# First full kernel: layer norm, gated recurrent scan and routed top-2 expert network in raw per-engine streams with hand-placed semaphores

A Trainium2 kernel in raw Bass, reviewed for correctness before it was run.

## The reference

~~~python
import numpy as np
import jax
import jax.numpy as jnp
def _softmax(x, axis=-1):
    return jax.nn.softmax(x, axis=axis)
def _gelu(x):
    return jax.nn.gelu(x, approximate=True)
def _silu(x):
    return jax.nn.silu(x)
def _sigmoid(x):
    return jax.nn.sigmoid(x)
def _layernorm(x, axis=-1, eps=1e-05):
    m = jnp.mean(x, axis=axis, keepdims=True)
    v = jnp.var(x, axis=axis, keepdims=True)
    return (x - m) / jnp.sqrt(v + eps)
def _scatter_add(tgt, idx, src, axis=0):
    return tgt.at[idx].add(src)
def _segment_sum(src, seg, n):
    return jax.ops.segment_sum(src, seg, n)
kernel_name = 'mk_prb_d1_jaxref_r8_fab4a4'
def setup_inputs(seed: int=0):
    np.random.seed(seed)
    _w = jnp.asarray
    def _L0_attn_setup():
        import jax, jax.numpy as jnp
        import numpy as np
        EPS = 1e-08
        GROUPS = 128
        def log_g(x):
            return jnp.where(x >= 0, jnp.log(jax.nn.relu(x) + 0.5 + EPS), -jax.nn.softplus(-x) + EPS)
        def grouped_linear(x, W):
            B, S, D = x.shape
            G = W.shape[0]
            xg = x.reshape(B, S, G, D // G)
            y = jnp.einsum('bsgi,goi->bsgo', xg, W)
            return y.reshape(B, S, -1)
        def parallel_scan_log(log_coeffs, log_values):
            a_star = jnp.cumsum(log_coeffs + EPS, axis=1)
            log_h0_plus_b_star = jax.lax.cumlogsumexp(log_values - a_star, axis=1)
            return jnp.exp(a_star + log_h0_plus_b_star)
        key = jax.random.key(seed)
        k_x, k_f, k_i, k_h = jax.random.split(key, 4)
        B, S, D, H = (4, 1024, 128, 128)
        din_g, dout_g = (D // GROUPS, H // GROUPS)
        fan_in = din_g
        bound = 1.0 / np.sqrt(fan_in)
        x_t = jax.random.normal(k_x, (B, S, D), dtype=jnp.float32)
        Wf = jax.random.uniform(k_f, (GROUPS, dout_g, din_g), jnp.float32, -bound, bound)
        Wi = jax.random.uniform(k_i, (GROUPS, dout_g, din_g), jnp.float32, -bound, bound)
        Wh = jax.random.uniform(k_h, (GROUPS, dout_g, din_g), jnp.float32, -bound, bound)
        return {'x_t': x_t, 'Wf': Wf, 'Wi': Wi, 'Wh': Wh}
    _L0_attn_in = _L0_attn_setup()
    def _L0_ffn_setup():
        import jax, jax.numpy as jnp
        import numpy as np
        TOP_K = 2
        key = jax.random.key(seed)
        ks = jax.random.split(key, 5)
        B, T, D, F, E = (4, 256, 128, 512, 8)
        s = 0.02
        return {'x': jax.random.normal(ks[0], (B, T, D), jnp.float32), 'gate_w': jax.random.normal(ks[1], (D, E), jnp.float32) * s, 'w1': jax.random.normal(ks[2], (E, D, F), jnp.float32) * s, 'w3': jax.random.normal(ks[3], (E, D, F), jnp.float32) * s, 'w2': jax.random.normal(ks[4], (E, F, D), jnp.float32) * s}
    _L0_ffn_in = _L0_ffn_setup()
    _d = {'L0_attn_x_t': _L0_attn_in['x_t'], 'L0_attn_Wf': _L0_attn_in['Wf'], 'L0_attn_Wi': _L0_attn_in['Wi'], 'L0_attn_Wh': _L0_attn_in['Wh'], 'L0_ffn_gate_w': _L0_ffn_in['gate_w'], 'L0_ffn_w1': _L0_ffn_in['w1'], 'L0_ffn_w3': _L0_ffn_in['w3'], 'L0_ffn_w2': _L0_ffn_in['w2']}
    _x0 = _d['L0_attn_x_t']
    _d['L0_attn_x_t'] = jax.random.normal(jax.random.fold_in(jax.random.key(seed), 1), (8, 256, 128), dtype=_x0.dtype)
    del _x0
    return _d
def reference(L0_attn_x_t, L0_attn_Wf, L0_attn_Wi, L0_attn_Wh, L0_ffn_gate_w, L0_ffn_w1, L0_ffn_w3, L0_ffn_w2):
    def _L0_attn_ref(x_t, Wf, Wi, Wh):
        import jax, jax.numpy as jnp
        import numpy as np
        EPS = 1e-08
        GROUPS = 128
        def log_g(x):
            return jnp.where(x >= 0, jnp.log(jax.nn.relu(x) + 0.5 + EPS), -jax.nn.softplus(-x) + EPS)
        def grouped_linear(x, W):
            B, S, D = x.shape
            G = W.shape[0]
            xg = x.reshape(B, S, G, D // G)
            y = jnp.einsum('bsgi,goi->bsgo', xg, W)
            return y.reshape(B, S, -1)
        def parallel_scan_log(log_coeffs, log_values):
            a_star = jnp.cumsum(log_coeffs + EPS, axis=1)
            log_h0_plus_b_star = jax.lax.cumlogsumexp(log_values - a_star, axis=1)
            return jnp.exp(a_star + log_h0_plus_b_star)
        f_gate = grouped_linear(x_t, Wf)
        i_gate = grouped_linear(x_t, Wi)
        hidden = grouped_linear(x_t, Wh)
        diff = jax.nn.softplus(-f_gate) - jax.nn.softplus(-i_gate)
        log_f = -jax.nn.softplus(diff)
        log_i = -jax.nn.softplus(-diff)
        log_values = log_i + log_g(hidden)
        h_t = parallel_scan_log(log_f, log_values)
        return h_t
    def _L0_ffn_ref(x, gate_w, w1, w3, w2):
        import jax, jax.numpy as jnp
        import numpy as np
        TOP_K = 2
        logits = jnp.einsum('btd,de->bte', x, gate_w)
        probs = jax.nn.softmax(logits, axis=-1)
        expert_weights, expert_indices = jax.lax.top_k(probs, TOP_K)
        expert_weights = expert_weights / expert_weights.sum(-1, keepdims=True)
        E = w1.shape[0]
        out = jnp.zeros_like(x)
        for i in range(E):
            wi = jnp.where(expert_indices == i, expert_weights, 0.0).sum(-1)
            h = jax.nn.silu(jnp.einsum('btd,df->btf', x, w1[i])) * jnp.einsum('btd,df->btf', x, w3[i])
            out = out + jnp.einsum('btf,fd->btd', h, w2[i]) * wi[..., None]
        return out
    x = L0_attn_x_t
    xn = _layernorm(x, axis=-1)
    x = x + _L0_attn_ref(xn, L0_attn_Wf, L0_attn_Wi, L0_attn_Wh) + _L0_ffn_ref(xn, L0_ffn_gate_w, L0_ffn_w1, L0_ffn_w3, L0_ffn_w2)
    return x
_drawn_inputs = setup_inputs
def setup_inputs(seed=0):
    import zlib
    import numpy as np
    out = dict(_drawn_inputs(seed))
    spreads = {}
    factors = {'L0_ffn_gate_w': 8.0,
     'L0_ffn_w1': 8.0,
     'L0_ffn_w3': 8.0,
     'L0_ffn_w2': 8.0,
     'L0_attn_Wf': 6.197,
     'L0_attn_Wi': 5.353}
    for name, (base, spread) in spreads.items():
        noise = np.random.default_rng([zlib.crc32(name.encode()), seed]).standard_normal(out[name].shape)
        drawn = base * np.exp(spread * noise) if base else spread * noise
        out[name] = jnp.asarray(drawn.astype(out[name].dtype))
    for name, factor in factors.items():
        out[name] = (out[name] * factor).astype(out[name].dtype)
    return out
~~~

## The kernel

A first version; none has passed the check yet.

The kernel computes a layer norm, a minGRU-style recurrence as a direct linear scan per channel, and a top-2 mixture of experts, and adds the recurrence and the experts to the residual. Tokens are ranked per expert on chip and packed into 39 blocks of 128 slots, each block belonging to one expert. One-hot matmuls invert the slot map, and indirect DMAs gather the inputs and scatter the results. The block loop is software-pipelined over four engines with four-deep rings, a short unrolled head and tail, and counted loops whose semaphore targets come from the loop register.

~~~python
from contextlib import ExitStack
import concourse.bass as bass
from concourse import mybir
ALU = mybir.AluOpType
ACT = mybir.ActivationFunctionType
AX = mybir.AxisListType
F32 = mybir.dt.float32
F16 = mybir.dt.float16
BF16 = mybir.dt.bfloat16
I32 = mybir.dt.int32
P = 128
TOP_K = 2
LN_EPS = 1e-5
LOOP = 4
LAG = 6
def bcast(ap, pattern, offset=0):
    return bass.AP(ap.tensor, ap.offset + offset, [list(ap.ap[0])] + pattern)
def mixed_layer(nc, x, Wf, Wi, Wh, gate_w, w1, w3, w2, out):
    B, S, D = x.shape
    E, _, F = w1.shape
    T = B * S
    NT = T // P
    FC = F // P
    NSET = TOP_K * NT
    NB = T * TOP_K // P + E - 1
    GROUPS = NB // LOOP
    assert D == P and T <= 2 ** 11 and LAG < 2 * LOOP < NB
    HALF = NT // 2
    x_rows = x.rearrange("b (h p) d -> p (b h) d", p=P)
    out_rows = out.rearrange("b (h p) d -> p (b h) d", p=P)
    xn_rows = nc.dram_tensor("xn_rows", [T, D], F32).ap()
    y_rows = nc.dram_tensor("y_rows", [(TOP_K * NT + NB) * P, D], F32).ap()
    with ExitStack() as ctx:
        def sb(name, shape, dt=F32):
            return ctx.enter_context(nc.sbuf_tensor(name, shape, dt))
        def sem(name):
            return ctx.enter_context(nc.semaphore(name))
        w1_sb = sb("w1_sb", [P, E * F])
        w3_sb = sb("w3_sb", [P, E * F])
        w2_sb = sb("w2_sb", [P, E * FC * D])
        gate_sb = sb("gate_sb", [P, E])
        wf_col = sb("wf_col", [P, 1])
        wi_col = sb("wi_col", [P, 1])
        wh_col = sb("wh_col", [P, 1])
        ident = sb("ident", [P, P])
        before = sb("before", [P, P], BF16)
        ones = sb("ones", [P, P], BF16)
        lower_expert = sb("lower_expert", [P, E, E])
        choice_no = sb("choice_no", [P, TOP_K])
        block_edge = sb("block_edge", [P, NT])
        block_no = sb("block_no", [P, NB])
        slot_no = sb("slot_no", [P, P])
        token_no1 = sb("token_no1", [P, NT])
        dump_row = sb("dump_row", [P, NB])
        keep_going = sb("keep_going", [P, E, NT])
        xs = sb("xs", [P, NT, D])
        xc = sb("xc", [P, NT, D])
        xsq = sb("xsq", [P, NT, D])
        xn = sb("xn", [P, NT, D])
        mean = sb("mean", [P, NT])
        var = sb("var", [P, NT])
        root = sb("root", [P, NT])
        newton = sb("newton", [P, NT])
        rstd = sb("rstd", [P, NT])
        logits = sb("logits", [P, NT, E])
        beats = sb("beats", [P, NT, E, E])
        ties = sb("ties", [P, NT, E, E])
        rank = sb("rank", [P, NT, E])
        chosen = sb("chosen", [P, NT, E], BF16)
        is_choice = sb("is_choice", [P, TOP_K, NT, E])
        top_logit = sb("top_logit", [P, TOP_K, NT])
        picked = sb("picked", [P, TOP_K, NT, E])
        share = sb("share", [P, TOP_K, NT])
        gap = sb("gap", [P, NT])
        gap_exp = sb("gap_exp", [P, NT])
        gap_sum = sb("gap_sum", [P, NT])
        count = sb("count", [P, E])
        over_edge = sb("over_edge", [P, E, NT])
        blocks = sb("blocks", [P, E])
        blocks_end = sb("blocks_end", [P, E])
        first_block = sb("first_block", [P, E])
        run_add = sb("run_add", [P, E, NT])
        tile_base = sb("tile_base", [P, E, NT])
        slot_of = sb("slot_of", [P, NT, E])
        slot = sb("slot", [P, NSET])
        slot_i = sb("slot_i", [P, NSET], I32)
        slot_block = sb("slot_block", [P, NSET], I32)
        slot_row = sb("slot_row", [P, NSET], I32)
        in_row = sb("in_row", [P, NSET, P], F16)
        in_block = sb("in_block", [P, NSET, NB], F16)
        inv1 = sb("inv1", [P, TOP_K, NB])
        second = sb("second", [P, NB])
        any1 = sb("any1", [P, NB])
        empty = sb("empty", [P, NB])
        source = sb("source", [P, NB])
        dest_a = sb("dest_a", [P, NB])
        dest_b = sb("dest_b", [P, NB])
        index = sb("index", [P, NB, 2], I32)
        passed = sb("passed", [1, NB, E])
        expert_f = sb("expert_f", [1, NB])
        expert_at = sb("expert_at", [1, NB], I32)
        base = sb("base", [P, NT, D])
        xnT = sb("xnT", [P, T])
        f_gate = sb("f_gate", [P, T])
        i_gate = sb("i_gate", [P, T])
        f_ln = sb("f_ln", [P, T])
        i_ln = sb("i_ln", [P, T])
        hid = sb("hid", [P, T])
        xg = sb("xg", [P, LOOP, D])
        xgT = sb("xgT", [P, LOOP, P])
        silu = sb("silu", [P, LOOP, F])
        hb = sb("hb", [P, LOOP, F])
        hT = sb("hT", [P, LOOP, F])
        yb = sb("yb", [P, LOOP, D])
        idx_in = sb("idx_in", [P, LOOP, 1], I32)
        idx_out = sb("idx_out", [P, LOOP, 1], I32)
        y_first = f_gate[:, :].rearrange("p (t d) -> p t d", d=D)
        y_second = hid[:, :].rearrange("p (t d) -> p t d", d=D)
        bank = [ctx.enter_context(nc.psum_tensor(f"bank{n}", [P, 512], F32)) for n in range(8)]
        gate_ps, up_ps, hT_ps = bank[0:2], bank[2:4], bank[4]
        xgT_ps, y_ps = bank[5][:, 0:P], bank[6][:, 0:P]
        x_in = sem("x_in")
        cols_in = sem("cols_in")
        weights_in = sem("weights_in")
        consts_ready = sem("consts_ready")
        ident_zero = sem("ident_zero")
        ln_step = sem("ln_step")
        squared = sem("squared")
        root_ready = sem("root_ready")
        xn_ready = sem("xn_ready")
        xn_stored = sem("xn_stored")
        xnT_ps_ready = sem("xnT_ps_ready")
        xnT_ready = sem("xnT_ready")
        logits_ready = sem("logits_ready")
        rt = sem("rt")
        chosen_ready = sem("chosen_ready")
        counts_ready = sem("counts_ready")
        gap_ready = sem("gap_ready")
        gap_exp_ready = sem("gap_exp_ready")
        onehots_ready = sem("onehots_ready")
        inverse_ready = sem("inverse_ready")
        index_ready = sem("index_ready")
        expert_ready = sem("expert_ready")
        gru_act = sem("gru_act")
        gru_dve = sem("gru_dve")
        h_ready = sem("h_ready")
        h_tok_ready = sem("h_tok_ready")
        h_tok_used = sem("h_tok_used")
        idx_in_ready = sem("idx_in_ready")
        idx_out_ready = sem("idx_out_ready")
        gathered = [sem(f"gathered{j}") for j in range(LOOP)]
        xgT_ps_ready = sem("xgT_ps_ready")
        xgT_ready = sem("xgT_ready")
        gate_done = sem("gate_done")
        up_done = sem("up_done")
        silu_ready = sem("silu_ready")
        hb_ready = sem("hb_ready")
        hT_ps_ready = sem("hT_ps_ready")
        hT_ready = sem("hT_ready")
        y_ps_ready = sem("y_ps_ready")
        yb_ready = sem("yb_ready")
        scattered = [sem(f"scattered{j}") for j in range(LOOP)]
        y_back = sem("y_back")
        fin = sem("fin")
        out_stored = sem("out_stored")
        block = ctx.enter_context(nc.Block())
        def number(g, c):
            return c if g is None else g * LOOP + c
        def need(eng, what, g, c):
            if g is not None:
                eng.wait_ge(what, g * LOOP + (c + 1))
            elif c >= 0:
                eng.wait_ge(what, c + 1)
        def landed(eng, what, g, c):
            turns = c // LOOP + 1
            if g is not None:
                eng.wait_ge(what[c % LOOP], g * 16 + 16 * turns)
            elif c >= 0:
                eng.wait_ge(what[c % LOOP], 16 * turns)
        @block.sync
        def _(sp):
            for h in range(2):
                sp.dma_start(xs[:, h * HALF:(h + 1) * HALF, :],
                             x_rows[:, h * HALF:(h + 1) * HALF, :]).then_inc(x_in, 16)
            sp.dma_start(gate_sb[:, :], gate_w).then_inc(cols_in, 16)
            for dst, src in ((wf_col, Wf), (wi_col, Wi), (wh_col, Wh)):
                sp.dma_start(dst[:, :], src.rearrange("g o i -> g (o i)")).then_inc(cols_in, 16)
            sp.dma_start(w1_sb[:, :].rearrange("p (e f) -> p e f", e=E),
                         w1.rearrange("e p f -> p e f")).then_inc(weights_in, 16)
            sp.dma_start(w3_sb[:, :].rearrange("p (e f) -> p e f", e=E),
                         w3.rearrange("e p f -> p e f")).then_inc(weights_in, 16)
            sp.dma_start(w2_sb[:, :].rearrange("p (e c d) -> p e c d", e=E, c=FC),
                         w2.rearrange("e (c p) d -> p e c d", p=P)).then_inc(weights_in, 16)
            sp.wait_ge(xn_ready, 1)
            sp.dma_start(xn_rows.rearrange("(t p) d -> p t d", p=P), xn[:, :, :]).then_inc(xn_stored, 16)
            for j in range(LOOP):
                landed(sp, scattered, None, NB - 1 - (NB - 1 - j) % LOOP)
            for k, dst in enumerate((y_first, y_second)):
                sp.dma_start(dst, y_rows[k * T:(k + 1) * T, :].rearrange("(t p) d -> p t d", p=P)
                             ).then_inc(y_back, 16)
            sp.wait_ge(fin, 4)
            sp.dma_start(out_rows, base[:, :, :]).then_inc(out_stored, 16)
            sp.wait_ge(out_stored, 16)
        @block.gpsimd
        def _(pool):
            nc.gpsimd.memset(ident[:, :], 0.0).then_inc(ident_zero, 1)
            nc.gpsimd.memset(before[:, :], 1.0).then_inc(ident_zero, 1)
            nc.gpsimd.memset(lower_expert[:, :, :], 1.0).then_inc(ident_zero, 1)
            nc.gpsimd.memset(keep_going[:, :, :], 1.0).then_inc(ident_zero, 1)
            nc.gpsimd.memset(ones[:, :], 1.0).then_inc(consts_ready, 1)
            pool.wait_ge(ident_zero, 4)
            nc.gpsimd.affine_select(out=ident[:, :], in_=ident[:, :], compare_op=ALU.not_equal, fill=1.0,
                                    base=0, pattern=[[-1, P]], channel_multiplier=1).then_inc(consts_ready, 1)
            nc.gpsimd.affine_select(out=before[:, :], in_=before[:, :], compare_op=ALU.is_gt, fill=0.0,
                                    base=0, pattern=[[1, P]], channel_multiplier=-1).then_inc(consts_ready, 1)
            nc.gpsimd.affine_select(out=lower_expert[:, :, :], in_=lower_expert[:, :, :], compare_op=ALU.is_gt,
                                    fill=0.0, base=0, pattern=[[1, E], [-1, E]],
                                    channel_multiplier=0).then_inc(consts_ready, 1)
            nc.gpsimd.memset(keep_going[:, :, 0:1], 0.0).then_inc(consts_ready, 1)
            for tile, pattern, start, per_partition in (
                    (choice_no[:, :], [[1, TOP_K]], 0, 0), (block_edge[:, :], [[P, NT]], 0, 0),
                    (block_no[:, :], [[1, NB]], 0, 0), (slot_no[:, :], [[1, P]], 0, 0),
                    (token_no1[:, :], [[P, NT]], 1, 1), (dump_row[:, :], [[P, NB]], TOP_K * T + 1, 1)):
                nc.gpsimd.iota(tile, pattern, base=start, channel_multiplier=per_partition,
                               allow_small_or_imprecise_dtypes=True).then_inc(consts_ready, 1)
            def gather(g, c):
                j = c % LOOP
                need(pool, xgT_ps_ready, g, c - LOOP)
                nc.gpsimd.tensor_copy(idx_in[:, j, :], index[:, bass.ds(number(g, c), 1), 0]).then_inc(idx_in_ready, 1)
                need(pool, idx_in_ready, g, c)
                pool.nop(nofuse=True)
                nc.gpsimd.indirect_dma_start(
                    xg[:, j, :], None, xn_rows, bass.IndirectOffsetOnAxis(ap=idx_in[:, j, :], axis=0)
                ).then_inc(gathered[j], 16)
            def scatter(g, c):
                j = c % LOOP
                landed(pool, scattered, g, c - LOOP)
                nc.gpsimd.tensor_copy(idx_out[:, j, :], index[:, bass.ds(number(g, c), 1), 1]).then_inc(idx_out_ready, 1)
                need(pool, idx_out_ready, g, c)
                need(pool, yb_ready, g, c)
                pool.nop(nofuse=True)
                nc.gpsimd.indirect_dma_start(
                    y_rows, bass.IndirectOffsetOnAxis(ap=idx_out[:, j, :], axis=0), yb[:, j, :], None
                ).then_inc(scattered[j], 16)
            pool.wait_ge(index_ready, 2)
            pool.wait_ge(xn_stored, 16)
            def pool_block(g, c):
                gather(g, c)
                if g is not None or c >= LAG:
                    scatter(g, c - LAG)
            for b in range(2 * LOOP):
                pool_block(None, b)
            with pool.Fori(0, GROUPS - 2) as g:
                for j in range(LOOP):
                    pool_block(g, j + 2 * LOOP)
            for b in range(GROUPS * LOOP, NB):
                pool_block(None, b)
            for b in range(NB - LAG, NB):
                scatter(None, b)
        @block.scalar
        def _(act):
            act.wait_ge(ln_step, 2)
            nc.scalar.activation(xsq[:, :, :], xc[:, :, :], ACT.Square).then_inc(squared, 1)
            act.wait_ge(ln_step, 4)
            nc.scalar.activation(root[:, :], var[:, :], ACT.Sqrt).then_inc(root_ready, 1)
            for q in range(NT // 4):
                act.wait_ge(xnT_ps_ready, q + 1)
                nc.scalar.activation(xnT[:, q * 512:(q + 1) * 512], bank[q][:, :], ACT.Copy).then_inc(xnT_ready, 1)
            act.wait_ge(cols_in, 64)
            act.wait_ge(xnT_ready, NT // 4)
            nc.scalar.activation(f_gate[:, :], xnT[:, :], ACT.Copy, scale=wf_col[:, 0:1]).then_inc(gru_act, 1)
            nc.scalar.activation(i_gate[:, :], xnT[:, :], ACT.Copy, scale=wi_col[:, 0:1]).then_inc(gru_act, 1)
            nc.scalar.activation(f_ln[:, :], xnT[:, :], ACT.Abs, scale=wf_col[:, 0:1]).then_inc(gru_act, 1)
            nc.scalar.activation(i_ln[:, :], xnT[:, :], ACT.Abs, scale=wi_col[:, 0:1]).then_inc(gru_act, 1)
            act.wait_ge(gru_act, 3)
            nc.scalar.activation(f_ln[:, :], f_ln[:, :], ACT.Exp, scale=-1.0).then_inc(gru_act, 1)
            act.wait_ge(gru_act, 4)
            nc.scalar.activation(i_ln[:, :], i_ln[:, :], ACT.Exp, scale=-1.0).then_inc(gru_act, 1)
            act.wait_ge(gap_ready, 1)
            nc.scalar.activation(gap_exp[:, :], gap[:, :], ACT.Exp).then_inc(gap_exp_ready, 1)
            act.wait_ge(gru_act, 5)
            nc.scalar.activation(f_ln[:, :], f_ln[:, :], ACT.Ln, bias=1.0).then_inc(gru_act, 1)
            act.wait_ge(gru_act, 6)
            nc.scalar.activation(i_ln[:, :], i_ln[:, :], ACT.Ln, bias=1.0).then_inc(gru_act, 1)
            nc.scalar.activation(hid[:, :], xnT[:, :], ACT.Sigmoid, scale=wh_col[:, 0:1]).then_inc(gru_act, 1)
            act.wait_ge(gru_dve, 3)
            nc.scalar.activation(i_gate[:, :], f_ln[:, :], ACT.Sigmoid).then_inc(gru_act, 1)
            nc.scalar.activation(f_gate[:, :], f_ln[:, :], ACT.Sigmoid, scale=-1.0).then_inc(gru_act, 1)
            def gate(g, c):
                j = c % LOOP
                need(act, gate_done, g, c)
                need(act, hb_ready, g, c - LOOP)
                nc.scalar.activation(silu[:, j, :], gate_ps[j % 2][:, :], ACT.Silu).then_inc(silu_ready, 1)
            def result(g, c):
                need(act, y_ps_ready, g, c)
                landed(act, scattered, g, c - LOOP)
                nc.scalar.activation(yb[:, c % LOOP, :], y_ps, ACT.Copy).then_inc(yb_ready, 1)
            def act_block(g, c):
                gate(g, c)
                if g is not None or c >= 2:
                    result(g, c - 2)
            for b in range(LOOP):
                act_block(None, b)
            nc.scalar.preload_act_table(ACT.Silu)
            with act.Fori(0, GROUPS - 1) as g:
                for j in range(LOOP):
                    act_block(g, j + LOOP)
            for b in range(GROUPS * LOOP, NB):
                act_block(None, b)
            result(None, NB - 2)
            result(None, NB - 1)
        @block.vector
        def _(dve):
            dve.wait_ge(x_in, 32)
            nc.vector.tensor_reduce(mean[:, :], xs[:, :, :], AX.X, ALU.add, negate=True).then_inc(ln_step, 1)
            dve.wait_ge(ln_step, 1)
            nc.vector.scalar_tensor_tensor(out=xc[:, :, :].rearrange("p t d -> p t d"),
                                           in0=bcast(mean[:, :], [[1, NT], [0, D]]), scalar=1.0 / D,
                                           in1=xs[:, :, :], op0=ALU.mult, op1=ALU.add).then_inc(ln_step, 1)
            dve.wait_ge(squared, 1)
            nc.vector.tensor_reduce(var[:, :], xsq[:, :, :], AX.X, ALU.add).then_inc(ln_step, 1)
            dve.wait_ge(ln_step, 3)
            nc.vector.tensor_scalar(var[:, :], var[:, :], 1.0 / D, LN_EPS, ALU.mult, ALU.add).then_inc(ln_step, 1)
            dve.wait_ge(ln_step, 4)
            dve.wait_ge(root_ready, 1)
            nc.vector.reciprocal(rstd[:, :], root[:, :]).then_inc(ln_step, 1)
            dve.wait_ge(ln_step, 5)
            nc.vector.tensor_tensor(newton[:, :], rstd[:, :], rstd[:, :], ALU.mult).then_inc(ln_step, 1)
            dve.wait_ge(ln_step, 6)
            nc.vector.tensor_tensor(newton[:, :], newton[:, :], var[:, :], ALU.mult).then_inc(ln_step, 1)
            dve.wait_ge(ln_step, 7)
            nc.vector.tensor_scalar(newton[:, :], newton[:, :], -0.5, 1.5, ALU.mult, ALU.add).then_inc(ln_step, 1)
            dve.wait_ge(ln_step, 8)
            nc.vector.tensor_tensor(rstd[:, :], rstd[:, :], newton[:, :], ALU.mult).then_inc(ln_step, 1)
            dve.wait_ge(ln_step, 9)
            nc.vector.tensor_tensor(xn[:, :, :], xc[:, :, :], bcast(rstd[:, :], [[1, NT], [0, D]]),
                                    ALU.mult).then_inc(xn_ready, 1)
            dve.wait_ge(logits_ready, 1)
            nc.vector.tensor_copy(logits[:, :, :].rearrange("p t e -> p (t e)"), bank[4][:, 0:NT * E]).then_inc(rt, 1)
            dve.wait_ge(rt, 1)
            theirs = bcast(logits[:, :, :], [[E, NT], [0, E], [1, E]])
            mine = bcast(logits[:, :, :], [[E, NT], [1, E], [0, E]])
            dve.wait_ge(consts_ready, 11)
            nc.vector.tensor_tensor(beats[:, :, :, :], theirs, mine, ALU.is_gt).then_inc(rt, 1)
            nc.vector.tensor_tensor(ties[:, :, :, :], theirs, mine, ALU.is_equal).then_inc(rt, 1)
            dve.wait_ge(rt, 3)
            nc.vector.tensor_tensor(ties[:, :, :, :].rearrange("p t e j -> p t (e j)"),
                                    ties[:, :, :, :].rearrange("p t e j -> p t (e j)"),
                                    bcast(lower_expert[:, :, :], [[0, NT], [1, E * E]]), ALU.mult).then_inc(rt, 1)
            dve.wait_ge(rt, 4)
            nc.vector.tensor_tensor(beats[:, :, :, :], beats[:, :, :, :], ties[:, :, :, :], ALU.add).then_inc(rt, 1)
            dve.wait_ge(rt, 5)
            nc.vector.tensor_reduce(rank[:, :, :], beats[:, :, :, :], AX.X, ALU.add).then_inc(rt, 1)
            dve.wait_ge(rt, 6)
            nc.vector.tensor_scalar(chosen[:, :, :], rank[:, :, :], float(TOP_K), None, ALU.is_lt).then_inc(chosen_ready, 1)
            nc.vector.tensor_tensor(is_choice[:, :, :, :].rearrange("p k t e -> p k (t e)"),
                                    bcast(rank[:, :, :], [[0, TOP_K], [1, NT * E]]),
                                    bcast(choice_no[:, :], [[1, TOP_K], [0, NT * E]]), ALU.is_equal).then_inc(rt, 1)
            dve.wait_ge(rt, 7)
            nc.vector.tensor_tensor(picked[:, :, :, :].rearrange("p k t e -> p k (t e)"),
                                    is_choice[:, :, :, :].rearrange("p k t e -> p k (t e)"),
                                    bcast(logits[:, :, :], [[0, TOP_K], [1, NT * E]]), ALU.mult).then_inc(rt, 1)
            dve.wait_ge(rt, 8)
            nc.vector.tensor_reduce(top_logit[:, :, :], picked[:, :, :, :], AX.X, ALU.add).then_inc(rt, 1)
            dve.wait_ge(rt, 9)
            nc.vector.tensor_tensor(gap[:, :], top_logit[:, 1, :], top_logit[:, 0, :], ALU.subtract).then_inc(gap_ready, 1)
            dve.wait_ge(gap_exp_ready, 1)
            nc.vector.tensor_scalar(gap_sum[:, :], gap_exp[:, :], 1.0, None, ALU.add).then_inc(rt, 1)
            dve.wait_ge(rt, 10)
            nc.vector.reciprocal(share[:, 0, :], gap_sum[:, :]).then_inc(rt, 1)
            dve.wait_ge(rt, 11)
            nc.vector.tensor_tensor(share[:, 1, :], share[:, 0, :], gap_exp[:, :], ALU.mult).then_inc(rt, 1)
            dve.wait_ge(counts_ready, 1)
            earlier_ps = bank[5][:, 0:NT * E]
            total_ps = bank[6][:, 0:NT * E]
            nc.vector.tensor_reduce(count[:, :], total_ps.rearrange("p (t e) -> p e t", e=E), AX.X, ALU.add).then_inc(rt, 1)
            nc.vector.tensor_copy(run_add[:, :, 1:NT], total_ps.rearrange("p (t e) -> p e t", e=E)[:, :, 0:NT - 1]).then_inc(rt, 1)
            dve.wait_ge(rt, 14)
            nc.vector.tensor_tensor(over_edge[:, :, :], bcast(count[:, :], [[1, E], [0, NT]]),
                                    bcast(block_edge[:, :], [[0, E], [1, NT]]), ALU.is_gt).then_inc(rt, 1)
            dve.wait_ge(rt, 15)
            nc.vector.tensor_reduce(blocks[:, :], over_edge[:, :, :], AX.X, ALU.add).then_inc(rt, 1)
            dve.wait_ge(rt, 16)
            nc.vector.tensor_tensor_scan(blocks_end[:, :], ones[:, 0:E], blocks[:, :], 0.0, ALU.mult, ALU.add).then_inc(rt, 1)
            dve.wait_ge(rt, 17)
            nc.vector.tensor_tensor(first_block[:, :], blocks_end[:, :], blocks[:, :], ALU.subtract).then_inc(rt, 1)
            dve.wait_ge(rt, 18)
            nc.vector.tensor_scalar(run_add[:, :, 0], first_block[:, :], float(P), None, ALU.mult).then_inc(rt, 1)
            dve.wait_ge(rt, 19)
            nc.vector.tensor_tensor_scan(tile_base[:, :, :].rearrange("p e t -> p (e t)"),
                                         keep_going[:, :, :].rearrange("p e t -> p (e t)"),
                                         run_add[:, :, :].rearrange("p e t -> p (e t)"), 0.0, ALU.mult,
                                         ALU.add).then_inc(rt, 1)
            dve.wait_ge(rt, 20)
            nc.vector.tensor_tensor(slot_of[:, :, :], earlier_ps.rearrange("p (t e) -> p t e", e=E),
                                    tile_base[:, :, :].rearrange("p e t -> p t e"), ALU.add).then_inc(rt, 1)
            dve.wait_ge(rt, 21)
            nc.vector.tensor_tensor(picked[:, :, :, :].rearrange("p k t e -> p k (t e)"),
                                    is_choice[:, :, :, :].rearrange("p k t e -> p k (t e)"),
                                    bcast(slot_of[:, :, :], [[0, TOP_K], [1, NT * E]]), ALU.mult).then_inc(rt, 1)
            dve.wait_ge(rt, 22)
            nc.vector.tensor_reduce(slot[:, :].rearrange("p (k t) -> p k t", k=TOP_K), picked[:, :, :, :],
                                    AX.X, ALU.add).then_inc(rt, 1)
            dve.wait_ge(rt, 23)
            nc.vector.tensor_copy(slot_i[:, :], slot[:, :]).then_inc(rt, 1)
            dve.wait_ge(rt, 24)
            nc.vector.tensor_scalar(slot_block[:, :], slot_i[:, :], 7, None, ALU.logical_shift_right).then_inc(rt, 1)
            nc.vector.tensor_scalar(slot_row[:, :], slot_i[:, :], P - 1, None, ALU.bitwise_and).then_inc(rt, 1)
            dve.wait_ge(rt, 25)
            nc.vector.tensor_tensor(in_block[:, :, :], bcast(slot_block[:, :], [[1, NSET], [0, NB]]),
                                    bcast(block_no[:, :], [[0, NSET], [1, NB]]), ALU.is_equal).then_inc(rt, 1)
            dve.wait_ge(rt, 27)
            nc.vector.tensor_tensor(in_row[:, :, :], bcast(slot_row[:, :], [[1, NSET], [0, P]]),
                                    bcast(slot_no[:, :], [[0, NSET], [1, P]]), ALU.is_equal).then_inc(onehots_ready, 1)
            nc.vector.tensor_tensor(in_block[:, :, :].rearrange("p (k t) b -> p k t b", k=TOP_K),
                                    in_block[:, :, :].rearrange("p (k t) b -> p k t b", k=TOP_K),
                                    bcast(token_no1[:, :], [[0, TOP_K], [1, NT], [0, NB]]), ALU.mult).then_inc(onehots_ready, 1)
            nc.vector.tensor_tensor(passed[:, :, :], bcast(block_no[0:1, :], [[1, NB], [0, E]]),
                                    bcast(first_block[0:1, :], [[0, NB], [1, E]]), ALU.is_ge).then_inc(rt, 1)
            dve.wait_ge(rt, 28)
            nc.vector.tensor_reduce(expert_f[:, :], passed[:, :, :], AX.X, ALU.add).then_inc(rt, 1)
            dve.wait_ge(rt, 29)
            nc.vector.tensor_scalar(expert_at[:, :], expert_f[:, :], float(F), -float(F), ALU.mult, ALU.add).then_inc(expert_ready, 1)
            dve.wait_ge(inverse_ready, 1)
            nc.vector.tensor_copy(inv1[:, :, :].rearrange("p k b -> p (k b)"), bank[0][:, 0:TOP_K * NB]).then_inc(rt, 1)
            dve.wait_ge(rt, 30)
            nc.vector.tensor_tensor(any1[:, :], inv1[:, 0, :], inv1[:, 1, :], ALU.add).then_inc(rt, 1)
            nc.vector.tensor_scalar(second[:, :], inv1[:, 1, :], 0.0, float(T), ALU.is_gt, ALU.mult).then_inc(rt, 1)
            dve.wait_ge(rt, 32)
            nc.vector.tensor_scalar(index[:, :, 0], any1[:, :], -1.0, 0.0, ALU.add, ALU.max).then_inc(index_ready, 1)
            nc.vector.scalar_tensor_tensor(out=empty[:, :], in0=any1[:, :], scalar=0.0, in1=dump_row[:, :],
                                           op0=ALU.is_equal, op1=ALU.mult).then_inc(rt, 1)
            nc.vector.scalar_tensor_tensor(out=dest_a[:, :], in0=any1[:, :], scalar=-1.0, in1=second[:, :],
                                           op0=ALU.add, op1=ALU.add).then_inc(rt, 1)
            dve.wait_ge(rt, 34)
            nc.vector.tensor_tensor(index[:, :, 1], dest_a[:, :], empty[:, :], ALU.add).then_inc(index_ready, 1)
            dve.wait_ge(gru_act, 7)
            nc.vector.scalar_tensor_tensor(out=f_gate[:, :], in0=f_gate[:, :], scalar=0.0, in1=f_ln[:, :],
                                           op0=ALU.min, op1=ALU.subtract).then_inc(gru_dve, 1)
            dve.wait_ge(gru_act, 8)
            nc.vector.scalar_tensor_tensor(out=i_gate[:, :], in0=i_gate[:, :], scalar=0.0, in1=i_ln[:, :],
                                           op0=ALU.min, op1=ALU.subtract).then_inc(gru_dve, 1)
            dve.wait_ge(gru_dve, 2)
            nc.vector.tensor_tensor(f_ln[:, :], i_gate[:, :], f_gate[:, :], ALU.subtract).then_inc(gru_dve, 1)
            dve.wait_ge(xnT_ready, NT // 4)
            nc.vector.tensor_scalar(i_ln[:, :], xnT[:, :], wh_col[:, 0:1], 0.0, ALU.mult, ALU.max).then_inc(gru_dve, 1)
            dve.wait_ge(gru_act, 9)
            dve.wait_ge(gru_dve, 4)
            nc.vector.scalar_tensor_tensor(out=hid[:, :], in0=hid[:, :], scalar=0.5, in1=i_ln[:, :],
                                           op0=ALU.min, op1=ALU.add).then_inc(gru_dve, 1)
            dve.wait_ge(gru_act, 10)
            dve.wait_ge(gru_dve, 5)
            nc.vector.tensor_tensor(hid[:, :], hid[:, :], i_gate[:, :], ALU.mult).then_inc(gru_dve, 1)
            dve.wait_ge(gru_act, 11)
            dve.wait_ge(gru_dve, 6)
            for r in range(B):
                seq = slice(r * S, (r + 1) * S)
                nc.vector.tensor_tensor_scan(i_ln[:, seq], f_gate[:, seq], hid[:, seq], 0.0, ALU.mult,
                                             ALU.add).then_inc(h_ready, 1)
            for q in range(NT // 4):
                dve.wait_ge(h_tok_ready, q + 1)
                nc.vector.tensor_tensor(base[:, 4 * q:4 * q + 4, :].rearrange("p t d -> p (t d)"), bank[q][:, :],
                                        xs[:, 4 * q:4 * q + 4, :].rearrange("p t d -> p (t d)"),
                                        ALU.add).then_inc(h_tok_used, 1)
            def turned_x(g, c):
                need(dve, xgT_ps_ready, g, c)
                need(dve, up_done, g, c - LOOP)
                nc.vector.tensor_copy(xgT[:, c % LOOP, :], xgT_ps).then_inc(xgT_ready, 1)
            def gated(g, c):
                j = c % LOOP
                need(dve, up_done, g, c)
                need(dve, silu_ready, g, c)
                need(dve, hT_ps_ready, g, c - LOOP)
                nc.vector.tensor_tensor(hb[:, j, :], silu[:, j, :], up_ps[j % 2][:, :], ALU.mult).then_inc(hb_ready, 1)
            def turned_h(g, c):
                need(dve, hT_ps_ready, g, c)
                need(dve, y_ps_ready, g, c - LOOP)
                nc.vector.tensor_copy(hT[:, c % LOOP, :], hT_ps[:, :]).then_inc(hT_ready, 1)
            def dve_block(g, c, last=False):
                if not last:
                    turned_x(g, c + 1)
                gated(g, c)
                if g is not None or c > 0:
                    turned_h(g, c - 1)
            turned_x(None, 0)
            for b in range(LOOP):
                dve_block(None, b)
            with dve.Fori(0, GROUPS - 1) as g:
                for j in range(LOOP):
                    dve_block(g, j + LOOP)
            for b in range(GROUPS * LOOP, NB):
                dve_block(None, b, last=b == NB - 1)
            turned_h(None, NB - 1)
            dve.wait_ge(y_back, 32)
            dve.wait_ge(rt, 34)
            nc.vector.tensor_tensor(y_first, y_first, bcast(share[:, 0, :], [[1, NT], [0, D]]),
                                    ALU.mult).then_inc(fin, 1)
            nc.vector.tensor_tensor(y_second, y_second, bcast(share[:, 1, :], [[1, NT], [0, D]]),
                                    ALU.mult).then_inc(fin, 1)
            dve.wait_ge(fin, 2)
            nc.vector.tensor_tensor(y_first, y_first, y_second, ALU.add).then_inc(fin, 1)
            dve.wait_ge(fin, 3)
            nc.vector.tensor_tensor(base[:, :, :], base[:, :, :], y_first, ALU.add).then_inc(fin, 1)
        @block.tensor
        def _(pe):
            pe.wait_ge(consts_ready, 11)
            pe.wait_ge(xn_ready, 1)
            for t in range(NT):
                last = nc.tensor.transpose(bank[t // 4][:, (t % 4) * P:(t % 4 + 1) * P], xn[:, t, :], ident[:, :])
                if t % 4 == 3:
                    last.then_inc(xnT_ps_ready, 1)
            pe.wait_ge(cols_in, 64)
            for t in range(NT):
                if t % 4 == 0:
                    pe.wait_ge(xnT_ready, t // 4 + 1)
                last = nc.tensor.matmul(bank[4][:, t * E:(t + 1) * E], xnT[:, t * P:(t + 1) * P], gate_sb[:, :],
                                        start=True, stop=True)
            last.then_inc(logits_ready, 1)
            pe.wait_ge(chosen_ready, 1)
            picks = chosen[:, :, :].rearrange("p t e -> p (t e)")
            nc.tensor.matmul(bank[5][:, 0:NT * E], before[:, :], picks, start=True, stop=True)
            nc.tensor.matmul(bank[6][:, 0:NT * E], ones[:, :], picks, start=True, stop=True).then_inc(counts_ready, 1)
            pe.wait_ge(onehots_ready, 2)
            for k in range(TOP_K):
                for t in range(NT):
                    last = nc.tensor.matmul(bank[0][:, k * NB:(k + 1) * NB], in_row[:, k * NT + t, :],
                                            in_block[:, k * NT + t, :], start=(t == 0), stop=(t == NT - 1))
            last.then_inc(inverse_ready, 1)
            pe.wait_ge(h_ready, B)
            pe.wait_ge(index_ready, 2)
            for t in range(NT):
                last = nc.tensor.transpose(bank[t // 4][:, (t % 4) * P:(t % 4 + 1) * P], i_ln[:, t * P:(t + 1) * P],
                                           ident[:, :])
                if t % 4 == 3:
                    last.then_inc(h_tok_ready, 1)
            def weights_of(g, c):
                return pe.value_load(expert_at[0:1, bass.ds(number(g, c), 1)], min_val=0, max_val=(E - 1) * F)
            def turn_x(g, c):
                landed(pe, gathered, g, c)
                need(pe, xgT_ready, g, c - 1)
                nc.tensor.transpose(xgT_ps, xg[:, c % LOOP, :], ident[:, :]).then_inc(xgT_ps_ready, 1)
            def up(g, c):
                j = c % LOOP
                at = weights_of(g, c)
                need(pe, xgT_ready, g, c)
                need(pe, silu_ready, g, c - 2)
                need(pe, hb_ready, g, c - 2)
                nc.tensor.matmul(gate_ps[j % 2][:, :], xgT[:, j, :], w1_sb[:, bass.ds(at, F)], start=True,
                                 stop=True).then_inc(gate_done, 1)
                nc.tensor.matmul(up_ps[j % 2][:, :], xgT[:, j, :], w3_sb[:, bass.ds(at, F)], start=True,
                                 stop=True).then_inc(up_done, 1)
            def turn_h(g, c):
                need(pe, hb_ready, g, c)
                need(pe, hT_ready, g, c - 1)
                for f in range(FC):
                    last = nc.tensor.transpose(hT_ps[:, f * P:(f + 1) * P], hb[:, c % LOOP, f * P:(f + 1) * P],
                                               ident[:, :])
                last.then_inc(hT_ps_ready, 1)
            def down(g, c):
                at = weights_of(g, c)
                need(pe, hT_ready, g, c)
                need(pe, yb_ready, g, c - 1)
                for f in range(FC):
                    last = nc.tensor.matmul(y_ps, hT[:, c % LOOP, f * P:(f + 1) * P],
                                            w2_sb[:, bass.ds(at + f * D, D)], start=(f == 0), stop=(f == FC - 1))
                last.then_inc(y_ps_ready, 1)
            def pe_block(g, c, last=False):
                if not last:
                    turn_x(g, c + 1)
                up(g, c)
                if g is not None or c > 0:
                    turn_h(g, c - 1)
                if g is not None or c > 1:
                    down(g, c - 2)
            pe.wait_ge(h_tok_used, NT // 4)
            pe.wait_ge(weights_in, 48)
            pe.wait_ge(expert_ready, 1)
            turn_x(None, 0)
            for b in range(LOOP):
                pe_block(None, b)
            with pe.Fori(0, GROUPS - 1) as g:
                for j in range(LOOP):
                    pe_block(g, j + LOOP)
            for b in range(GROUPS * LOOP, NB):
                pe_block(None, b, last=b == NB - 1)
            turn_h(None, NB - 1)
            down(None, NB - 2)
            down(None, NB - 1)
_INS = ['L0_attn_x_t', 'L0_attn_Wf', 'L0_attn_Wi', 'L0_attn_Wh', 'L0_ffn_gate_w', 'L0_ffn_w1', 'L0_ffn_w3', 'L0_ffn_w2']
_OUTS = [((8, 256, 128), 'float32')]
def kernel(**inputs):
    import numpy as _np
    import concourse.bacc as _bacc
    from concourse import mybir as _mybir
    from concourse.bass_utils import run_bass_kernel_spmd as _run
    nc = _bacc.Bacc("TRN2", target_bir_lowering=False, num_devices=1)
    arrays, args = {}, []
    for name in _INS:
        a = _np.ascontiguousarray(inputs[name])
        arrays[f"in_{name}_dram"] = a
        args.append(nc.dram_tensor(f"in_{name}_dram", a.shape, _mybir.dt.from_np(a.dtype), kind="ExternalInput").ap())
    for i, (shape, dtype) in enumerate(_OUTS):
        dt = _mybir.dt.from_np(_np.dtype(dtype))
        args.append(nc.dram_tensor(f"out_{i}_dram", shape, dt, kind="ExternalOutput").ap())
    mixed_layer(nc, *args)
    r = _run(nc, [arrays], core_ids=[0])
    got = tuple(r.results[0][f"out_{i}_dram"] for i in range(len(_OUTS)))
    return got[0]
~~~

## The check

The check is the build for the chip, then a run in the instruction-level simulator with its race detector on. The run must end, and the outputs must be finite and agree with the reference within bounds. The ways it can end:

A. it passes
B. a data race: two accesses to the same memory (SBUF, PSUM or DRAM) that nothing orders, a PSUM bank conflict among them
C. a semaphore race: a wait that different increments can meet, or an increment or clear that is not ordered with a wait and can change what the wait sees
D. deadlock or hang: instructions wait on each other for ever, whether the build finds the cycle, the simulator stops, or the run times out
E. NaN or inf turns up in an output or on the way
F. wrong values: finite, but they differ from the reference by more than the check allows
G. a read of memory that was never written or still holds another tile's data, or an access out of bounds
H. the build refuses the kernel: no space, an operand or instruction that the hardware rules do not allow, or a check of the builder such as low-precision accumulation
I. the chip stops the program with an error

## The review, before the run

Sizes: T=2048, NT=16, NB=32+7=39, GROUPS=9, HALF=8. The sum of ceil(count/128) over 8 experts is at most 39, so NB suffices.

**Ring buffers in the block loop (highest risk).** Every reuse has a guard.
- `xg`: the gather waits `xgT_ps_ready` of c-4.
- `xgT`: waits `up_done` of c-4.
- `silu`: waits `hb_ready` of c-4.
- `hb`: waits `hT_ps_ready` of c-4.
- `hT`: waits `y_ps_ready` of c-4.
- `yb` and `idx_out`: wait `scattered[j]` of c-4.
- `idx_in`: its earlier DMA is covered because PE waited on `gathered` before raising `xgT_ps_ready`.

**PSUM.** Gate and up banks 0-3 alternate on `j % 2`, guarded by `silu_ready` and `hb_ready` of c-2. Banks 4, 5 and 6 are guarded by `hT_ready`, `xgT_ready` and `yb_ready` of c-1. Earlier users are finished: bank 0's inverse before `index_ready` 2, the h transposes by `h_tok_used` 4, and the counts in banks 5/6 before `onehots_ready`. Packed start=True groups overwrite disjoint columns sequentially. The Trainium skill's "PSUM — Partial Sum Buffer" says a start clears bits, not data, so the logits and both inverse groups survive.

**Trips.** Pool gathers 0-7, 8-35 (7 trips), 36-38. It scatters 0-1, 2-29, 30-32, 33-38. PE, ACT and DVE run 0-3, 4-35 (8 trips), 36-38, with drains for the lagging stages. `landed` with c=-2 gives turns=0 and slot 2, hence g*16, which is right. The final SP waits are 160, 160, 160, 144, matching 10, 10, 10 and 9 scatters. At most one DMA is in flight per `gathered`/`scattered` semaphore.

**Deadlock.** PE block c runs turn_x(c+1), up(c), turn_h(c-1), down(c-2). Its needs come from block c-1 or earlier on DVE and ACT. Gather(c+1) sits behind scatter(c-6), which needs only result(c-6). ACT's result(c-2) needs scatter(c-6), issued in Pool block c after a gather needing only turn_x(c-4). No cycle appears.

**Setup counts.** `ident_zero` reaches 4. `consts_ready` is 1+3+1+6=11. The `rt` steps 1-34 cover each same-engine dependence. `gru_act` 1-11 and `gru_dve` 1-6 order the in-place reuse of `f_ln`, `i_ln` and the gates. DVE's read of `wh_col` is covered through ACT's `cols_in` wait. Reuse of `f_gate`/`hid` as `y_first`/`y_second` is ordered through the whole scatter chain.

**Indices.** Ties go to the lower expert, as in top_k. `tile_base` restarts at t=0 through `keep_going`. Token+1 is at most 2048, exact in F16. An empty slot gathers row 0 and writes row 4096+p+128b, at most 9087 of 9088. Those rows are unique and never read; rows 0..4095 are each written once. `expert_at` is at most 3584, so every dynamic slice ends by 4096.

**Numerics.** `min(f,0) - ln(1+exp(-|f|))` is log-sigmoid, and the two sigmoids give the normalised gates. `min(sigmoid,0.5)+max(wx,0)` equals g. The scan restarts from zero for each sequence of 256. The root gets a Newton step. The routed path is fp32.

**Space and operands.** SBUF totals about 197 KiB, under the roughly 208 KiB stated by the skill's "SBUF — State Buffer". PSUM uses exactly 8 banks. Vector patterns have at most three free dimensions, with at most one PSUM input. Matmul pairs share a dtype.

**Least trust.** Up to four scatters into `y_rows` can be in flight. Real rows are disjoint, but a detector that charges each scatter with the whole tensor would report a write-write race. Next come builder questions: int32 against fp32 in `is_equal`, `ACT.Copy` with a pointer scale, and register-valued waits. None of these shows an actual fault in the code.

Chances: A 66%, B 9%, C 3%, D 4%, E 1%, F 5%, G 2%, H 9%, I 1%.

Forecast: A.

## The result

The version passed the check.

## Why

The printed pass means the build accepted the kernel, the run ended, the detector stayed quiet and the values agreed. No earlier try and no cut-down run is shown, so each slip below is worked from the code and was not run.

**Loop-register waits.** `landed` computes `turns = c // LOOP + 1`. In Pool's counted loop at j=0, `scatter(g, c - LAG)` gets c=2 and waits with c=-2. Floor division gives turns 0, slot 2 and a target of `g * 16`. Block 4g+2 has exactly g earlier scatters in slot 2, so the target is exact. Rounding toward zero would ask for 16 at g=0. That wait stands in Pool's stream before the scatter of block 2, which is the first to raise `scattered[2]`, so Pool would wait on itself.

**Scatter lag.** On Pool, `scatter(k)` follows `gather(k + LAG)` and waits for `yb_ready`. On PE, `down(k)` sits in block k+2, after `turn_x(k + 3)`, which waits for gather k+3. LAG = 6 puts that gather ahead of the scatter. With LAG = 2, Pool block 2 would wait in `scatter(0)`, and `gather(3)` would come later in the same stream. PE would stop in `turn_x(3)` before `down(0)`, so neither engine could move.

**DMA semaphores.** `gather` of block c waits for `xgT_ps_ready` of c-4, so four gathers can be in flight. Each slot has its own semaphore, and PE waited for its previous 16 before raising `xgT_ps_ready`. With one shared semaphore, increments of a later gather could fill the count awaited for an earlier one.

**Accumulation in bank 0.** The inverse runs all 16 tiles of k=0 and then all of k=1, with `start=(t == 0)`. The second start clears only written-bits, and the first sums are complete by then. Swapping the two loops would let k=1's start clear the bits under k=0's open sum. On a chip its next matmul would overwrite, and indices would be lost.

**Scatter destinations.** A filled slot writes row token, or token + T for a second choice. An empty slot writes `TOP_K*T + p + 128*b`, since `dump_row` starts at `TOP_K * T + 1` and `dest_a` holds -1. Rows 0..4095 are therefore each written once, and no two writes share a row. SP waits 160, 160, 160 and 144 before reading them back.

**Exact indices.** Token numbers plus one reach 2048, which F16 holds exactly; `assert ... T <= 2 ** 11` protects this. BF16 one-hots would round the larger token numbers.

**Late reuse.** DVE's last add on `base` has no direct wait on `h_tok_used`. The chain supplies it: PE waits `pe.wait_ge(h_tok_used, NT // 4)` before the first `turn_x`, and DVE later waits on signals raised after that.

The pass does not settle how the detector treats overlapping indirect scatters into one tensor. It shows only that these were not reported. Nor does it give the margin of error, or how close any routing tie came.

## On a chip

The Trainium skill's "ScalarE: Activation LUTs" describes table-based cubic fits, with `Exp` measured up to 165 ULP off. The Newton step on `rstd` should shrink the `Sqrt` error, by the code. Whether the logits on a chip round closely enough to keep every near-tie in the routing the same rests on nothing shown.

## The review in hindsight

The forecast was right. What decided it was counting blocks per engine and per slot, down to "`landed` with c=-2 gives turns=0 and slot 2, hence g*16, which is right", together with the final waits of 160, 160, 160 and 144. Those places could most easily have been off by one.

The deadlock paragraph reached the right answer and looked at the Pool lag from both sides: gather(c+1) standing behind scatter(c-6), and ACT's result(c-2) needing scatter(c-6). It did not state the limit behind the first: `gather(k + 3)` must precede `scatter(k)`, which is why LAG cannot fall to 2.

The review also passed over the final `base` add, whose order against the earlier write runs through PE and the block loop. That order holds.

Its main doubt, a whole-tensor charge for the scatters into `y_rows`, did not come up in the run. The doubts about mixed dtypes, `ACT.Copy` with a pointer scale and register-valued waits are answered by the pass as far as the build and the simulator go.

## What to carry to other kernels

In a hand-synchronised loop whose semaphore targets come from a loop register, compute the target for the first trip with the lagged, possibly negative index, and compare it with the number of earlier increments on that slot. Where one engine both feeds and drains a pipeline, list its instructions in order and check that every feed a drain depends on comes before it. Give each DMA slot in flight its own semaphore where a wait counts only some of the DMAs in flight, and where accumulation groups in a PSUM bank each begin with a start on the same partitions, finish one before starting the next there.
